# A change to a kernel

A Trainium2 kernel in raw Bass. Each change is traced through the code before it is run; then its result is given, and at the end why.

## The kernel

This version passes the check below. Parts that the changes do not touch are left out, as marked.

~~~python
from contextlib import ExitStack
import numpy as np
import concourse.bass as bass
from concourse import mybir
F32 = mybir.dt.float32
BF16 = mybir.dt.bfloat16
I32 = mybir.dt.int32
ALU = mybir.AluOpType
ACT = mybir.ActivationFunctionType
AX = mybir.AxisListType
P = 128
B, Q = 32, 32
T = B * Q
KEYS = 257
NT = T // P
HB = 512
HALVES = (0, 1)
HD = 8
LN_EPS = 1e-5
SHAPE_SCALE = float(1.0 / np.sqrt(np.float32(HD)))
# ... lines 21 to 23 left out
GROUPS = {"mean": P, "head_mean": HD, "pair_mean": 2 * HD}
# ... lines 25 to 36 left out
WIDX = {n: i for i, n in enumerate([w for w, _ in WEIGHTS] + MORE_WEIGHTS)}
# ... lines 38 to 41 left out
    "L1_xattn_temperature", "L1_xattn_gamma", "L1_attn_b_proj", "L1_attn_b_dwc",
    "L1_ffn_Wout_b", "L3_xattn_b_q", "L3_xattn_b_k", "L3_xattn_b_v", "L3_xattn_b_o",
    "L3_attn_bo", "L3_attn_kln_w", "L3_attn_kln_b", "L3_attn_qln_w", "L3_attn_qln_b", "L3_ffn_bs2",
]
VIDX = {n: i for i, n in enumerate(VECTORS)}
def rope_tables():
    inv_freq = (1.0 / np.float32(10000.0) ** (np.arange(0, HD, 2, dtype=np.float32) / HD)).astype(np.float32)
    pos = np.arange(Q, dtype=np.float32)
    freqs = np.repeat(pos[:, None] * inv_freq[None, :], 2, axis=-1).astype(np.float32)
    sv = ((np.arange(0, HD, 2, dtype=np.float32) + np.float32(0.4 * HD)) / np.float32(1.4 * HD)).astype(np.float32)
    power = ((pos - Q // 2) / np.float32(512.0)).astype(np.float32)
    scale = (sv[None, :] ** power[:, None]).astype(np.float32)
    scale = np.concatenate([scale, scale], axis=-1)
    c, s = np.cos(freqs), np.sin(freqs)
    inv = np.float32(1.0) / scale
    return [x.T.astype(np.float32) for x in (c * scale, s * scale, c * inv, s * inv)]
def constant_blocks():
    p = np.arange(P)[:, None]
    c = np.arange(P)[None, :]
    head, col = p // HD, c // HD
    rot = np.zeros((P, P), np.float32)
    for i in range(0, P, 2):
        rot[i + 1, i] = -1.0
        rot[i, i + 1] = 1.0
    rope = [np.tile(x, (P // HD, 1)) for x in rope_tables()]
    q32 = np.arange(Q)[None, :]
    blocks = {
        "ident": p == c,
        "mean": np.full((P, P), 1.0 / P),
        "in_four": (p % 32) // HD == c // 32,
        "causal_cap": np.where(q32 <= p % 32, BIG, -BIG),
        "causal_keep": (p % 32) <= q32,
        "q_of": p % 32 == q32,
        "own_head": p // 32 == (c % 32) // HD,
        "batch_of": p // 32 == np.arange(4)[None, :],
        "ones": np.ones((P, P)),
        "same_head": head == col,
        "same_batch": p // 32 == c // 32,
        "own_eight": (p % 32) // HD == q32 // HD,
        "head_mean": (head == col) / HD,
        "pair_mean": (p // 16 == c // 16) / 16.0,
        "in_two": (p % 32) // 16 == np.arange(64)[None, :] // 32,
        "rot": rot,
        "rope": np.concatenate(rope, axis=1),
        "until_row": (p // 32 == c // 32) & (p <= c),
        "key_back": np.broadcast_to(np.arange(KEYS)[None, :] - 512.0, (P, KEYS)),
        "slot_iota": np.broadcast_to(np.arange(T)[None, :], (P, T)),
        "slot_of": p + P * np.arange(NT)[None, :],
        "until": p <= c,
        "before16": np.broadcast_to((np.arange(16)[None, :] < np.arange(16)[:, None]).reshape(1, 256), (P, 256)),
        "rest16": np.broadcast_to(15.0 - np.arange(16)[None, :], (P, 16)),
        "in_eight": (p % 64) // HD == np.arange(256)[None, :] // 32,
        "side": np.where(p % 64 >= 32, p % 32 // 12, -1) == np.arange(2)[None, :],
# ... lines 95 to 100 stand in the diff
def part_selectors(n):
    r = np.arange(3 * n)[None, :, None] % n == np.arange(n)[:, None, None]
    return np.ascontiguousarray(np.broadcast_to(r, (n, 3 * n, P))).astype(mybir.dt.np(BF16))
CONST_COLS = {}
_at = 0
for _name, _block in constant_blocks().items():
    CONST_COLS[_name] = (_at, _block.shape[1])
    _at += _block.shape[1]
CONST_WIDTH = _at
EARLY = CONST_COLS["ones"][0]
FAMILIES = {
    "q_projected": [(n, 2) for n in ("l0x_q", "l0a_q", "l1x_qa", "l1f_q", "l2a_q", "l3x_q", "l3a_q")],
    "k_projected": [(n, 2) for n in ("l0x_k", "l0a_k", "l2a_k", "l3a_k")],
# ... lines 114 to 163 left out
    "tokens_placed": [("l1f_lp", 1), ("l2f_disp", 8)],
    "tokens_mixed": [("l1f_r", 2), ("l2f_out", 2)],
    "operands_spread": [("l0a_wide", 4)],
    "second_scores": [("l0b_scores", 4), ("l2x_s", 8)],
    "second_masked": [("l0b_masked", 8), ("l2x_hit", 8)],
    "second_kept": [("l0b_pt", 4), ("l2x_sim", 8)],
    "second_outputs": [("l0b_o", 4), ("l2x_pv", 8)],
    "second_taken": [("l0b_o_read", 4), ("l2x_x", 8)],
    "second_values": [("l0b_vs", 4), ("l2x_hc", 8)],
    "ctx_c0": [("l1x_c0", 64), ("l2x_c0", 64), ("l2f_v0", 32), ("l3x_c0", 64)],
    "ctx_c1": [("l1x_c1", 64), ("l2x_c1", 64), ("l2f_v1", 32), ("l3x_c1", 64)],
    "ctx_c2": [("l1x_c2", 64), ("l2x_c2", 64), ("l2f_v2", 32), ("l3x_c2", 64)],
    "ctx_c3": [("l1x_c3", 64), ("l2x_c3", 64), ("l2f_v3", 32), ("l3x_c3", 64)],
# ... lines 177 to 183 stand in the diff
    _n = 0
    for _name, _count in _members:
        FAMILY[_name] = (_family, _n)
        _n += _count
def build(nc, io):
    ctx = ExitStack()
    with ctx:
        def sb(name, shape, dt=F32):
            return ctx.enter_context(nc.sbuf_tensor(name, shape, dt))
        sems = {}
        def sem(name):
            name = FAMILY.get(name, (name, 0))[0]
            if name not in sems:
                sems[name] = ctx.enter_context(nc.semaphore(name))
            return sems[name]
        def since(name, n):
            return n + FAMILY.get(name, (name, 0))[1]
        ps = ctx.enter_context(nc.psum_tensor("ps", [P, 8, HB], F32))
# ... lines 202 to 206 left out
        SCRATCH = sb("SCRATCH", [P, 6, T])
        A0, A1, A2, A3, A4, A5 = (SCRATCH[:, i, :] for i in range(6))
        TOK = sb("TOK", [P, NT, P])
        CT32 = sb("CT32", [P, B, Q])
        SHARED = sb("SHARED", [P, 12416])
        def part_of_shared(at, pattern, **sizes):
            n = int(np.prod(list(sizes.values())))
            return SHARED[:, at:at + n].rearrange(pattern, **sizes)
        MASKED = part_of_shared(0, "p (b c) -> p b c", b=B, c=P)
        SM = part_of_shared(4096, "p (r h k) -> p r h k", r=2, h=32, k=Q)
        PR = part_of_shared(6144, "p (r h k) -> p r h k", r=2, h=32, k=Q)
        PT = part_of_shared(8192, "p (r c) -> p r c", r=2, c=2 * HB)
        OM = part_of_shared(10240, "p (r c) -> p r c", r=2, c=2 * HB)
        KALL = part_of_shared(0, "p (b k) -> p b k", b=B, k=KEYS)
        QB = part_of_shared(B * KEYS, "p (b c) -> p b c", b=16, c=2 * P)
        DIFF = sb("DIFF", [P, 2, 16, Q])
        ST = sb("ST", [P, 4, 64])
        def cst(name):
            a, n = CONST_COLS[name]
            return CST[:, a:a + n]
# ... lines 227 to 230 left out
        def half(x, h):
            return x[:, h * HB:(h + 1) * HB]
        def tile4(x, t):
            return x[:, t * P:(t + 1) * P].rearrange("p (b q) -> p b q", b=4)
        def over(x, axis, n):
            y = x.unsqueeze(axis)
            shape = list(y.shape)
            shape[axis] = n
            return y.broadcast_to(shape)
# ... lines 240 to 244 left out
        LASTT = sb("LASTT", [P, B])
        MBIAS = sb("MBIAS", [P, KEYS], BF16)
        SELQ = sb("SELQ", [P, 2 * P], BF16)
        MASKI = sb("MASKI", [P, KEYS], I32)
        INVT = sb("INVT", [P, 1])
        HEADS = sb("HEADS", [P, 2, P])
        PX = sb("PX", [P, 2, 4, KEYS])
# ... lines 252 to 258 left out
        def by_columns(pe, out, lhs, rhs):
            for c in range(0, P, 32):
                m = pe.matmul(out[c:c + 32], lhs[:, c:c + 32], rhs, start=True, stop=True)
# ... lines 262 to 281 left out
        def inverse_scalar(act, name, n, mat, bank, eps):
            for h in HALVES:
                act.wait_ge(sem(name + "_var"), since(name + "_var", 2 * n + h + 1))
                w4 = 4 * P // GROUPS[mat]
                act.activation(ROOT[:, h, 0:w4], ps[:, bank + h, 0:w4], ACT.Sqrt, bias=eps).then_inc(sem(name + "_sd"), 1)
# ... lines 287 to 302 left out
        def norm_scalar(act, name, n, xc, sq, mat, eps, bank=0, between=None):
# ... lines 304 to 310 left out
            inverse_scalar(act, name, n, mat, bank + 2, eps)
            if between:
                between(1)
        def norm_vector(dve, name, n, src, xc, sq, mat, out, out_ready, bank=0, between=None):
            for h in HALVES:
                dve.wait_ge(sem(name + "_mean"), since(name + "_mean", 2 * n + h + 1))
                dve.tensor_tensor(half(xc, h), half(src, h), ps[:, bank + h, :], ALU.subtract).then_inc(sem(name + "_xc"), 1)
# ... lines 318 to 322 left out
            for h in HALVES:
                dve.wait_ge(sem(name + "_spread"), since(name + "_spread", 2 * n + h + 1))
                dve.tensor_tensor(half(out, h), half(xc, h), ps[:, bank + h, :], ALU.mult).then_inc(sem(out_ready), 1)
# ... lines 326 to 341 left out
        def spread(pool, name, src, ready, base=0, out=MASKED):
            for t in range(NT):
                if t % 4 == 0:
                    pool.wait_ge(sem(ready), since(ready, base + t // 4 + 1))
                pool.tensor_tensor(out[:, 4 * t:4 * t + 4, :].rearrange("p b (h q) -> p b h q", h=4),
                                   over(tile4(src, t), 2, 4),
                                   over(cst("in_four").rearrange("p (h q) -> p h q", h=4), 1, 4),
# ... lines 349 to 380 left out
        def block_take(dve, name, out, u, width=P):
            n = width // Q
            dve.wait_ge(sem(name + "_o"), since(name + "_o", u + 1))
            own = cst("in_four" if n == 4 else "in_two")
# ... lines 385 to 395 left out
        def block_softmax_vector(dve, name, out):
            for u in range(PAIRS + 2):
# ... lines 398 to 409 left out
                if 1 <= u <= PAIRS:
# ... lines 411 to 422 left out
                    if name == "l2a":
                        two = pr.rearrange("p (h j) k -> p h j k", j=2)
                        diff = DIFF[:, n % 2]
                        dve.scalar_tensor_tensor(out=diff, in0=two[:, :, 1], scalar=NEG_LAMBDA[:], in1=two[:, :, 0],
# ... lines 427 to 440 left out
        VBD = part_of_shared(4096, "p (b c) -> p b c", b=B, c=P)
        SMH = part_of_shared(8192, "p (r c) -> p r c", r=2, c=2 * HB)
        PTH = part_of_shared(10240, "p (r c) -> p r c", r=2, c=2 * HB)
        def heads_values_tensor(pe, bank, src, weight, u):
            own = weight.rearrange("p (g h d) -> p h g d", g=4, h=4)
            for b in range(8):
                n = 8 * u + b
                for h in range(4):
                    m = pe.matmul(ps[32 * h:32 * h + 32, bank, b * Q:(b + 1) * Q], src[:, n * Q:(n + 1) * Q], own[:, h],
                                  start=True, stop=True)
            return m
        def heads_values_scalar(act, out, bank):
            for h in range(4):
                m = act.activation(out.rearrange("p b (g h d) -> p h (b g) d", g=4, d=HD)[:, h],
                                   ps[:, bank, 0:2 * P].rearrange("p (c d) -> p c d", d=HD),
                                   ACT.Copy, scale=cst("batch_of")[:, h:h + 1])
            return m
        def heads_products(pe, masked, other, u, after=None):
            if after is not None:
                for g in range(4):
                    pe.matmul(ps[:, g, 0:2 * P], SELQ[32 * g:32 * g + 32, 0:P], over(after[32 * g:32 * g + 32, :], 1, 8),
                              start=True, stop=False, skip_group_check=True)
            for b in range(8):
                n = 8 * u + b
                for g in range(4):
                    m = pe.matmul(ps[:, g, b * Q:(b + 1) * Q], masked[32 * g:32 * g + 32, n, :],
                                  other[32 * g:32 * g + 32, n * Q:(n + 1) * Q], start=(after is None), stop=True,
                                  skip_group_check=True)
            return m
        def heads_outputs(pe, bank, values, pt):
            for b in range(8):
                for g in range(4):
                    m = pe.matmul(ps[32 * g:32 * g + 32, bank, b * Q:(b + 1) * Q], values[:, b, 32 * g:32 * g + 32],
                                  pt[:, (8 * g + b) * Q:(8 * g + b + 1) * Q], start=True, stop=True)
            return m
        def heads_sums(pe, bank, pt):
            for g in range(4):
                m = pe.matmul(ps[32 * g:32 * g + 32, bank, 2 * P:4 * P], cst("own_head")[:, 0:32], pt[:, g * 2 * P:(g + 1) * 2 * P],
# ... lines 479 to 529 left out
        def l0x_tensor(pe):
# ... lines 531 to 551 left out
            for h in HALVES:
                pe.wait_ge(sem("l0x_y"), since("l0x_y", 2 * h + 2))
                pe.matmul(ps[:, h, :], w("L0_xattn_Wo"), half(A5, h), start=True, stop=True).then_inc(sem("l0x_out"), 1)
        def l0x_scalar(act):
# ... lines 556 to 564 left out
            for h in HALVES:
                act.wait_ge(sem("l0x_q"), since("l0x_q", h + 1))
                act.activation(half(A4, h), ps[:, 6 + h, :], ACT.Copy, scale=SHAPE_SCALE).then_inc(sem("l0x_qc"), 1)
            heads_scalar(act, "l0x", vtile)
        def l0x_vector(dve):
# ... lines 570 to 576 left out
            dve.drain().then_inc(sem("heads_masked"), 1)
            dve.reciprocal(INVT[:], vec("L1_xattn_temperature"))
            dve.wait_ge(sem("heads_folded"), since("heads_folded", 1))
            dve.tensor_copy(WNQ[:], ps[:, 5, 0:P])
            dve.tensor_copy(WNK[:], ps[:, 5, P:2 * P])
            dve.tensor_tensor(BN[:, 0:1], ps[:, 5, 2 * P:2 * P + 1], vec("L1_xattn_bnq"), ALU.add)
            dve.tensor_tensor(BN[:, 1:2], ps[:, 5, 2 * P + 1:2 * P + 2], vec("L1_xattn_bnk"), ALU.add)
            heads_vector(dve, "l0x", A5)
            add_to_residual(dve, "l0x_out", (0, 1), vec("L0_xattn_bo"))
        def l0x_gpsimd(pool):
            pool.wait_ge(sem("ld_cst"), since("ld_cst", 32))
            spread(pool, "l0x", A4, "l0x_qc")
        SQD = float(np.sqrt(np.float32(HD)))
# ... lines 590 to 599 stand in the diff
        PTB = PTXB[:, 0:4 * HB].rearrange("p (r c) -> p r c", r=2)
        RT = sb("RT", [P, 12, P])
        def half_tok(x, h):
            return x[:, 4 * h:4 * h + 4, :].rearrange("p t c -> p (t c)")
        def l0a_tensor(pe):
            def vtile(u):
                if u >= 2:
                    pe.wait_ge(sem("l0a_vs"), since("l0a_vs", u - 1))
                heads_values_tensor(pe, 4 + u % 2, XN, cst("ident"), u).then_inc(sem("l0a_hv"), 1)
            def gates(x, weight, bank, some):
                for t in some:
                    m = by_columns(pe, ps[:, bank, 16 * t:16 * t + 16], x[:, t * P:(t + 1) * P], weight)
                return m
# ... lines 613 to 630 left out
            for h in HALVES:
                for i, x, bank in ((1, A2, 2), (2, TOK[:].rearrange("p t c -> p (t c)"), 0)):
                    pe.wait_ge(sem("l0a_wide"), since("l0a_wide", 2 * h + i))
                    for t in range(4 * h, 4 * h + 4):
                        m = pe.transpose(ps[:, bank + h, t % 4 * P:(t % 4 + 1) * P], x[:, t * P:(t + 1) * P], cst("ident"))
# ... lines 636 to 639 left out
            for u in range(PAIRS + 2):
# ... lines 641 to 652 left out
                if u < PAIRS:
# ... lines 654 to 657 left out
                    heads_products(pe, MASKEDB, A4, u).then_inc(sem("l0b_scores"), 1)
# ... lines 659 to 673 left out
            for h in HALVES:
                pe.wait_ge(sem("l0a_yy"), since("l0a_yy", h + 1))
                pe.matmul(ps[:, h, :], w("L0_attn_cp_w"), half(A5, h), start=True, stop=True).then_inc(sem("l0a_out"), 1)
        def l0a_scalar(act):
# ... lines 678 to 684 left out
            for h in HALVES:
                act.wait_ge(sem("l0a_k2"), since("l0a_k2", h + 1))
                act.activation(half(A5, h), ps[:, h, :], ACT.Sigmoid, bias=K2B[:], scale=K2_SCALE).then_inc(sem("l0a_k2s"), 1)
# ... lines 688 to 701 left out
        def l0a_vector(dve):
            head16 = cst("same_head").rearrange("p (k g) -> p k g", g=HD)[:, :, 0]
# ... lines 704 to 721 left out
            for h in HALVES:
                dve.tensor_scalar(half(A4, h), half(A0, h), 1.0 / SQD, None, ALU.mult)
# ... lines 724 to 728 left out
            def wide(x):
                return x.rearrange("p (c d) -> p c d", d=HD)
            for h in HALVES:
                c = slice(64 * h, 64 * h + 64)
                dve.tensor_tensor(wide(half(A2, h)), over(RT[:, 4, c], 2, HD), over(RT[:, 1, c], 2, HD),
                                  ALU.mult).then_inc(sem("l0a_wide"), 1)
                dve.tensor_copy(wide(half_tok(TOK, h)), over(RT[:, 3, c], 2, HD)).then_inc(sem("l0a_wide"), 1)
# ... lines 736 to 740 left out
            for h in HALVES:
                dve.scalar_tensor_tensor(out=half(A4, h), in0=half(A4, h), scalar=0.02, in1=half(A4, h), op0=ALU.mult,
# ... lines 743 to 755 left out
            for u in range(PAIRS + 2):
# ... lines 757 to 768 left out
                if u >= 2:
                    n = u - 2
                    c = slice(2 * n * P, (2 * n + 2) * P)
                    dve.tensor_copy(batches(A5[:, c])[:, :, 0:1], batches(A2[:, c])[:, :, 0:1])
                    dve.wait_ge(sem("l0b_o"), since("l0b_o", n + 1))
                    dve.tensor_tensor(batches(A5[:, c])[:, :, 1:Q], batches(A2[:, c])[:, :, 1:Q],
# ... lines 775 to 779 left out
        def l0a_gpsimd(pool):
            spread(pool, "l0b", A5, "l0a_k2s", 0, MASKEDB)
# ... lines 782 to 784 left out
        EW = part_of_turns(0, "p (e a n) -> p e a n", e=E0, a=3, n=P)
# ... lines 786 to 822 left out
        def route_tensor(pe, weight, n, bank=0, tiles=range(NT)):
            for t in tiles:
                m = by_columns(pe, ps[:, bank, t * n:(t + 1) * n], XN[:, t * P:(t + 1) * P], weight)
            return m
        def turn_parts_tensor(pe, rows, name, bank=0):
            pe.wait_ge(sem(name + "_parts"), since(name + "_parts", 1))
            for t in range(NT):
                m = pe.matmul(ps[0:rows, bank + t // 4, (t % 4) * P:(t % 4 + 1) * P], PARTS[:, t, 0:rows], IDB[:], start=True, stop=True)
                if t % 4 == 3:
                    m.then_inc(sem(name + "_turned"), 1)
        def turn_parts_scalar(act, rows, name, bank=0):
            for h in HALVES:
                act.wait_ge(sem(name + "_turned"), since(name + "_turned", h + 1))
                act.copy(half(COMBT, h)[0:rows], ps[0:rows, bank + h, :]).then_inc(sem(name + "_combt"), 1)
        LEAD = 6
        def l0f_tensor(pe):
# ... lines 839 to 861 left out
            def down(e):
                for h in HALVES:
# ... lines 864 to 867 left out
                    pe.matmul(ps[:, 6 + h, :], EW[:, e, 2, :], half(UNIT[:, e % UNITS], h), start=(e == 0), stop=(e == E0 - 1),
                              skip_group_check=True).then_inc(sem("l0f_down"), 1)
# ... lines 870 to 985 left out
                    pool.tensor_tensor(half(UNIT[:, e % UNITS], h), half(SILU[:, e % 2], h), half(UP[:, e % 2], h),
                                       ALU.mult).then_inc(sem("l0f_unit"), 1)
        def l0f_sync(sp):
            def experts(k, a, b):
                sp.dma_start(EW[:, a:b].rearrange("p e a n -> p e (a n)"),
                             io["l0f_w"][a:b].rearrange("e p c -> p e c")).then_inc(sem("l0f_w%d" % k), 16)
            sp.wait_ge(sem("x_ready"), since("x_ready", 4))
            experts(0, 0, 2)
            experts(1, 2, 10)
            sp.dma_start(SEL, io["l0f_sel"].rearrange("e p c -> p e c")).then_inc(sem("l0f_sel"), 16)
            sp.wait_ge(sem("l0b_o"), since("l0b_o", PAIRS))
            experts(2, 10, E0)
        RING = 4
        LAG = 6
        CB = PTXB[:].rearrange("p (b k) -> p b k", b=8)
        VALL = part_of_turns(0, "p (b c) -> p b c", b=B, c=2 * P)
        PTX = PTXB[:, 0:4 * HB].rearrange("p (u r c) -> p u r c", u=2, r=2)
        RX = sb("RX", [P, 2, P])
        NEGMAX, NEGROW = RX[:, 0, :], RX[:, 1, :]
        OUTS = PX[:].rearrange("p r g k -> p (r g k)")[:, 0:2 * HB].rearrange("p (r c) -> p r c", r=2)
        SUMS = PX[:].rearrange("p r g k -> p (r g k)")[:, 2 * HB:3 * HB].rearrange("p (r c) -> p r c", r=2)
        QUADS = sb("QUADS", [P, 2, 4, P], BF16)
        ROWS = sb("ROWS", [P, 8, P], BF16)
        MAXP = sb("MAXP", [P, 2, P], BF16)
        MAXR = sb("MAXR", [P, 2, 2 * P], BF16)
        NEGP = sb("NEGP", [P, 3, P], BF16)
        LEFTQ = sb("LEFTQ", [P, 16])
# ... lines 1013 to 1018 stand in the diff
                    sp.wait_ge(sem(n + "_kv"), since(n + "_kv", 2 * (d - RING) + 2))
                r = d % RING
                if n == "l3x" and d < RING:
                    sp.wait_ge(sem("l2f_y"), since("l2f_y", DUOS - RING + 1 + d))
                sp.dma_start(CB[:, 2 * r:2 * r + 2, :], io["ctx"][:, 2 * d:2 * d + 2, :]).then_inc(sem(n + "_c%d" % r), 16)
        def kv_tensor(pe, n, wk, wv, b):
            r, p = b % 8, b % 2
            if p == 0:
                pe.wait_ge(sem(n + "_c%d" % (r // 2)), since(n + "_c%d" % (r // 2), 16 * (b // 8) + 16))
            if b == 0:
                pe.wait_ge(sem(n + "_vlc"), since(n + "_vlc", 1))
            if b >= 2:
                pe.wait_ge(sem(n + "_kev"), since(n + "_kev", b - 1))
            pe.matmul(ps[:, 4 + p, 0:KEYS], wk, CB[:, r, :], start=True, stop=True).then_inc(sem(n + "_k"), 1)
            if b >= 2:
                pe.wait_ge(sem(n + "_vev"), since(n + "_vev", b - 1))
            for c in range(2):
                m = pe.matmul(ps[:, 6 + p, c * P:(c + 1) * P], CB[:, r, c * P:(c + 1) * P], wv, start=True, stop=True)
            m.then_inc(sem(n + "_kv"), 1)
        def kv_scalar(act, n, func, bias, b):
            act.wait_ge(sem(n + "_k"), since(n + "_k", b + 1))
            act.activation(KALL[:, b, :], ps[:, 4 + b % 2, 0:KEYS], func, bias=bias).then_inc(sem(n + "_kev"), 1)
        def kv_vector(dve, n, b):
            dve.wait_ge(sem(n + "_kv"), since(n + "_kv", b + 1))
            dve.tensor_copy(VALL[:, b, :], ps[:, 6 + b % 2, 0:2 * P]).then_inc(sem(n + "_vev"), 1)
        def last_tensor(pe, n, wv, wo, bv):
            pe.matmul(ps[:, 4, 0:B], wv, LASTT[:], start=True, stop=True)
            pe.matmul(ps[:, 4, B:B + 1], wo, vec(bv), start=True, stop=True).then_inc(sem(n + "_vl"), 1)
        def last_vector(dve, n, bo):
            dve.wait_ge(sem(n + "_vl"), since(n + "_vl", 1))
            dve.tensor_copy(VLF[:], ps[:, 4, 0:B])
            dve.tensor_tensor(BO[:], ps[:, 4, B:B + 1], vec(bo), ALU.add)
            dve.drain().then_inc(sem(n + "_vlc"), 1)
        def scores_tensor(pe, n, masked, b):
            pe.wait_ge(sem(n + "_qb"), since(n + "_qb", b // 4 + 1))
            pe.wait_ge(sem(n + "_kev"), since(n + "_kev", b + 1))
            if b >= 1:
                pe.wait_ge(sem(n + "_mx"), since(n + "_mx", b))
            if b >= 5 and b % 4 == 1:
                pe.wait_ge(sem(n + "_ng"), since(n + "_ng", (b - 1) // 4))
            if masked:
                for g in range(4):
                    pe.matmul(ps[:, g, 0:KEYS], SELQ[32 * g:32 * g + 32, 0:P], MBIAS[32 * g:32 * g + 32, :], start=True, stop=False)
            for g in range(4):
                s = g % 2 * P
                m = pe.matmul(ps[:, g, 0:KEYS], QB[32 * g:32 * g + 32, b % 16, s:s + P], KALL[32 * g:32 * g + 32, b, :],
                              start=not masked, stop=True)
            m.then_inc(sem(n + "_a"), 1)
        def scores_vector(dve, n, b):
            dve.wait_ge(sem(n + "_a"), since(n + "_a", b + 1))
            dve.tensor_reduce(NEGMAX[:, 4 * b:4 * b + 4], ps[:, 0:4, 0:KEYS], AX.X, ALU.max, negate=True).then_inc(sem(n + "_mx"), 1)
        def parts_gpsimd(pool, n, k):
            pool.wait_ge(sem(n + "_mx"), since(n + "_mx", 4 * k + 4))
# ... lines 1072 to 1087 left out
        def turn_tensor(pe, n, k):
            pe.wait_ge(sem(n + "_pt"), since(n + "_pt", k + 1))
            pe.wait_ge(sem(n + "_mx"), since(n + "_mx", min(4 * k + 5, B)))
# ... lines 1091 to 1098 left out
        def turned_tensor(pe, n, masked, b):
            pe.wait_ge(sem(n + "_ng"), since(n + "_ng", b // 4 + 1))
            if b == 0:
                pe.wait_ge(sem(n + "_kev"), since(n + "_kev", B))
            else:
                pe.wait_ge(sem(n + "_ex"), since(n + "_ex", b))
            for c in range(2):
                for r in range(2):
                    pe.matmul(ps[:, 4 + r, c * 2 * P:(c + 1) * 2 * P], KALL[64 * r:64 * r + 64, b, c * P:(c + 1) * P],
                              QB[64 * r:64 * r + 64, b % 16, :], start=(c == 0), stop=False, skip_group_check=True)
            if masked:
                for c in range(2):
                    for r in range(2):
                        rows = slice(64 * r, 64 * r + 64)
                        m = pe.matmul(ps[:, 4 + r, c * 2 * P:(c + 1) * 2 * P], QUADS[rows, c, b % 4, :], MAXR[rows, b // 4 % 2, :],
                                      start=False, stop=True, skip_group_check=True)
            else:
                for r in range(2):
                    rows = slice(64 * r + 32, 64 * r + 64)
                    m = pe.matmul(ps[:, 4 + r, :].rearrange("p (c k) -> p c k", c=2), QUADS[rows, 0, b % 4, :],
                                  over(MAXR[rows, b // 4 % 2, :], 1, 2), start=False, stop=True, skip_group_check=True)
            m.then_inc(sem(n + "_st"), 1)
        def turned_scalar(act, n, b):
            act.wait_ge(sem(n + "_st"), since(n + "_st", b + 1))
            if b >= 2:
                act.wait_ge(sem(n + "_od"), since(n + "_od", b - 1))
            act.activation(PTX[:, b % 2], ps[:, 4:6, :], ACT.Exp).then_inc(sem(n + "_ex"), 1)
        def values_tensor(pe, n, b):
            m, s = b // 2, b % 2 * P
            bank = 6 + m % 2
            pe.wait_ge(sem(n + "_ex"), since(n + "_ex", b + 1))
            if b == 0:
# ... lines 1131 to 1151 stand in the diff
            two = SUMS[:, m % 2, :].rearrange("p (x h c) -> p x h c", x=4, h=2)
            pool.tensor_tensor(two, four[:, :, 0:2], four[:, :, 2:4], ALU.add)
            pool.drain()
            pool.tensor_tensor(SCRATCH[:, 3:5, 2 * m * Q:(2 * m + 2) * Q].rearrange("p x (b q) -> p x b q", b=2),
                               two[:, :, 0].rearrange("p (x b) q -> p x b q", x=2),
                               two[:, :, 1].rearrange("p (x b) q -> p x b q", x=2), ALU.add).then_inc(sem(n + "_yo"), 1)
        def spread_gpsimd(pool, n, t):
            if t >= 4:
                pool.wait_ge(sem(n + "_st"), since(n + "_st", 4 * t - 12))
            pool.tensor_tensor(QB[:, 4 * (t % 4):4 * (t % 4) + 4, :].rearrange("p b (h q) -> p b h q", h=8),
                               over(tile4(A1, t), 2, 8), over(cst("in_eight").rearrange("p (h q) -> p h q", h=8), 1, 4),
                               ALU.mult).then_inc(sem(n + "_qb"), 1)
        def product_gpsimd(pool, n):
            pool.wait_ge(sem(n + "_kev"), since(n + "_kev", B))
            pool.tensor_tensor(A0.rearrange("p (b q) -> p b q", q=Q), A1.rearrange("p (b q) -> p b q", q=Q),
                               KALL[:, :, KEYS - 1:KEYS].broadcast_to([P, B, Q]), ALU.mult).then_inc(sem(n + "_pr"), 1)
# ... lines 1168 to 1179 left out
        def last_scores_tensor(pe, n, masked, h):
# ... lines 1181 to 1183 left out
            pe.matmul(ps[:, h, :], cst("same_head"), half(A0, h), start=True, stop=False, skip_group_check=True)
            if masked:
                pe.matmul(ps[:, h, :], MASKL[:], over(SELQ[0:Q, 0:Q], 1, 16), start=False, stop=False, skip_group_check=True)
            out = ps[:, h, :].rearrange("p (o e q) -> p e o q", o=2, e=8)
            for e in range(8):
                for j in range(3):
                    m = pe.matmul(out[:, e], ROWS[:, e, :], NEGP[:, j, 2 * h * Q:(2 * h + 2) * Q].rearrange("p (o q) -> p o q", o=2),
                                  start=False, stop=(e == 7 and j == 2), skip_group_check=True)
            m.then_inc(sem(n + "_ls"), 1)
        def last_scalar(act, n, h):
            act.wait_ge(sem(n + "_ls"), since(n + "_ls", h + 1))
            act.activation(half(A5, h), ps[:, h, :], ACT.Exp).then_inc(sem(n + "_el"), 1)
        def last_gpsimd(pool, n, h):
            pool.wait_ge(sem(n + "_el"), since(n + "_el", h + 1))
            pool.tensor_tensor(half(A1, h).rearrange("p (b q) -> p b q", q=Q), half(A5, h).rearrange("p (b q) -> p b q", q=Q),
                               over(VLF[:, 16 * h:16 * h + 16], 2, Q), ALU.mult).then_inc(sem(n + "_tl"), 1)
        PIECES = ((0, 8), (8, 16), (16, 24), (24, 28), (28, B))
        def finish_vector(dve, n, x):
# ... lines 1202 to 1215 stand in the diff
            pe.wait_ge(sem(n + "_q0"), since(n + "_q0", 2))
            for b in range(*SEGMENTS[2]):
                kv_tensor(pe, n, wk, wv, b)
                if b in EARLY_SCORES:
                    scores_tensor(pe, n, masked, EARLY_SCORES[b])
            turn_tensor(pe, n, 0)
            scores_tensor(pe, n, masked, 5)
            for i in range(B + 1):
                if i < B:
                    turned_tensor(pe, n, masked, i)
                if i % 4 == 3 and i + 1 < B:
                    turn_tensor(pe, n, (i + 1) // 4)
                if i >= 1:
                    values_tensor(pe, n, i - 1)
                if i + LAG < B:
# ... lines 1231 to 1236 stand in the diff
            for i in range(B):
                turned_scalar(act, n, i)
                if i in (27, 28):
                    last_scalar(act, n, i - 27)
        def ctx_vector(dve, n):
            for b in range(*SEGMENTS[2]):
                kv_vector(dve, n, b)
                if b in EARLY_SCORES:
                    scores_vector(dve, n, EARLY_SCORES[b])
            turn_vector(dve, n, 0)
            for i in range(B + 2):
                if i + LAG - 1 < B:
                    scores_vector(dve, n, i + LAG - 1)
                if i % 4 == 3 and i + 1 < B:
# ... lines 1251 to 1258 left out
        def ctx_gpsimd(pool, n):
# ... lines 1260 to 1266 left out
            for i in range(B + 2):
                if i % 4 == 2 and i + 2 < B:
# ... lines 1269 to 1302 left out
        def l1x_vector(dve):
            def kv(segment):
                if segment == 0:
                    last_vector(dve, "l1x", "L1_xattn_bo")
                    dve.tensor_copy(MASKL[:], MBIAS[0:Q, KEYS - 1:KEYS].broadcast_to([Q, P]))
# ... lines 1308 to 1342 left out
        def l1a_tensor(pe):
# ... lines 1344 to 1374 left out
            for h in HALVES:
# ... lines 1376 to 1382 left out
                for t in range(4 * h, 4 * h + 4):
                    for b in range(4):
                        n = (4 * t + b) * Q
                        for g in range(4):
                            m = pe.matmul(ps[32 * g:32 * g + 32, 4 + h, n % HB:n % HB + Q], KVX[:, t, b, g, :], A0[:, n:n + Q],
                                          start=True, stop=True)
                m.then_inc(sem("l1a_num"), 1)
            for h in HALVES:
# ... lines 1391 to 1393 left out
                pe.matmul(out, WCONV[:, 1, :], y, start=True, stop=False, skip_group_check=True)
                pe.matmul(out[:, :, 1:Q], WCONV[:, 0, :], y[:, :, 0:Q - 1], start=False, stop=False, skip_group_check=True)
                pe.matmul(out[:, :, 0:Q - 1], WCONV[:, 2, :], y[:, :, 1:Q], start=False, stop=True,
                          skip_group_check=True).then_inc(sem("l1a_out"), 1)
# ... lines 1398 to 1419 left out
        def l1a_vector(dve):
# ... lines 1421 to 1429 left out
            def heads(x):
                return x.rearrange("p (c d) -> p c d", d=HD)
            for h in HALVES:
                dve.wait_ge(sem("l1a_qkv"), since("l1a_qkv", h + 1))
                for x, at in ((0, P), (1, 0)):
                    dve.tensor_scalar(POS[:, x, 4 * h:4 * h + 4, :], ps[:, 4 - 4 * h:8 - 4 * h, at:at + P], 0.0, 1e-6,
                                      ALU.max, ALU.add).then_inc(sem("l1a_r"), 1)
            for h in HALVES:
# ... lines 1438 to 1445 left out
                dve.tensor_tensor(heads(half_tok(POS[:, 0], h)), heads(cube), over(total, 2, HD), ALU.mult).then_inc(sem("l1a_kf"), 1)
# ... lines 1447 to 1451 left out
            for h in HALVES:
# ... lines 1453 to 1471 left out
                dve.tensor_tensor(heads(cube), heads(cube), over(total, 2, HD), ALU.mult).then_inc(sem("l1a_qf"), 1)
# ... lines 1473 to 1477 left out
        CX = part_of_turns(0, "p (r b k) -> p r b k", r=4, b=4, k=KEYS)
        CTOK = part_of_turns(4 * 4 * KEYS, "p (r b c n) -> p r b c n", r=4, b=4, c=2, n=P)
        SIM = part_of_shared(4104, "p (r k) -> p r k", r=2, k=KEYS)
        HIT = part_of_shared(4618, "p (r k) -> p r k", r=2, k=KEYS)
        HITT = part_of_shared(5646, "p (r c n) -> p r c n", r=2, c=2, n=P)
        FOUND = part_of_shared(6158, "p (r n) -> p r n", r=2, n=P)
        SQC = part_of_shared(10240, "p (r b k) -> p r b k", r=2, b=4, k=KEYS)
# ... lines 1485 to 1495 left out
        def norms_tensor(pe, t, bank):
            pe.wait_ge(sem("l2x_sc"), since("l2x_sc", t + 1))
            for b in range(4):
                m = pe.matmul(ps[32 * b:32 * b + 32, bank, 0:KEYS], cst("ones")[:, 0:32], SQC[:, t % 2, b, :], start=True, stop=True)
            m.then_inc(sem("l2x_np"), 1)
        def roots_scalar(act, t, bank):
            act.wait_ge(sem("l2x_np"), since("l2x_np", t + 1))
            act.activation(RNB[:, t, :], ps[:, bank, 0:KEYS], ACT.Sqrt).then_inc(sem("l2x_nr"), 1)
# ... lines 1504 to 1584 left out
        def l2x_tensor(pe):
            ln_tensor(pe, 6)
            pe.wait_ge(sem("xn_ready"), since("xn_ready", 14))
            for t in range(NT + 2):
                if t < NT:
# ... lines 1590 to 1593 left out
                    for b in range(4):
                        n = (4 * t + b) * Q
                        m = pe.matmul(ps[32 * b:32 * b + 32, p, 0:KEYS], XN[:, n:n + Q], CX[:, t % 4, b, :], start=True, stop=True)
# ... lines 1597 to 1636 left out
        def l2x_vector(dve):
# ... lines 1638 to 1650 left out
            for t in range(NT + 2):
                if t < NT:
# ... lines 1653 to 1657 left out
                    dve.scalar_tensor_tensor(out=sim, in0=ps[:, p, 0:KEYS], scalar=RL[:, t // 4, t % 4:t % 4 + 1], in1=RNB[:, t, :],
# ... lines 1659 to 1667 left out
                if 1 <= t <= NT:
# ... lines 1669 to 1672 left out
                    dve.scalar_tensor_tensor(out=FOUND[:, p, :], in0=LASTB[:, u, :], scalar=HIT[:, p, KEYS - 1:KEYS],
# ... lines 1674 to 1683 left out
        LROW = sb("LROW", [P, 4, HD])
# ... lines 1685 to 1700 left out
        def l2a_scalar(act):
# ... lines 1702 to 1715 left out
            for h in HALVES:
                act.wait_ge(sem("l2a_y"), since("l2a_y", 2 * h + 2))
                act.activation(half(A1, h), half(A4, h), ACT.Square).then_inc(sem("l2a_sq"), 1)
            inverse_scalar(act, "l2a", 0, "pair_mean", 0, EPS[:, 0:1])
        def l2a_vector(dve):
# ... lines 1721 to 1730 left out
            def rotate(x, bank, k, out, done, scale):
                for h in HALVES:
# ... lines 1733 to 1735 left out
                    dve.tensor_tensor(batches(half(out, h)), batches(ps[:, bank + h, :]), over(rope[:, k + 1], 1, 16), ALU.mult)
                    dve.tensor_tensor(batches(half(A5, h)), batches(half(x, h)), over(rope[:, k], 1, 16), ALU.mult)
                    dve.drain()
                    dve.tensor_tensor(half(out, h), half(out, h), half(A5, h), ALU.add)
# ... lines 1740 to 1746 left out
            block_softmax_vector(dve, "l2a", A4)
            inverse_vector(dve, "l2a", 0, A1, "pair_mean")
            for h in HALVES:
                dve.wait_ge(sem("l2a_spread"), since("l2a_spread", h + 1))
                dve.scalar_tensor_tensor(out=half(A0, h), in0=half(A4, h), scalar=1.0 - LAMBDA_INIT, in1=ps[:, 4 + h, :],
# ... lines 1752 to 1757 left out
        DISPATCH = part_of_shared(0, "p (t s) -> p t s", t=NT, s=HB).bitcast(BF16)
        COLLECT = part_of_shared(4096, "p (s t) -> p s t", s=NT, t=HB).bitcast(BF16)
        XPARTS = part_of_shared(8192, "p (r t c) -> p r t c", r=3, t=NT, c=64).bitcast(BF16)
        YPARTS = part_of_shared(9728, "p (r t c) -> p r t c", r=3, t=NT, c=64).bitcast(BF16)
        W8 = part_of_turns(0, "p (r c) -> p r c", r=8, c=1024)
# ... lines 1763 to 1780 left out
        def l2f_tensor(pe):
# ... lines 1782 to 1788 left out
            pe.matmul(ps[:, 1, 0:P], UNTB[:, 0, :], OHB[:], start=True, stop=False, skip_group_check=True)
            for t in range(NT - 1):
                m = pe.matmul(ps[:, 1, 16 * t + 16:P].rearrange("p (t e) -> p t e", e=16), UNTB[:, 1, :],
                              over(OHB[:, 16 * t:16 * t + 16], 1, NT - 1 - t), start=False, stop=(t == NT - 2), skip_group_check=True)
# ... lines 1793 to 1851 left out
        def l2f_scalar(act):
# ... lines 1853 to 1857 left out
            for r in range(1, 3):
                act.wait_ge(sem("l2f_xl"), since("l2f_xl", r))
                act.copy(XPARTS[:, r], as_tiles((A5, A3)[r - 1])).then_inc(sem("l2f_xp"), 1)
# ... lines 1861 to 1875 left out
        def l2f_vector(dve):
            dve.tensor_copy(UNTB[:, 0, :], cst("until"))
            dve.tensor_copy(UNTB[:, 1, :], cst("ones"))
# ... lines 1879 to 1897 left out
            dve.tensor_tensor(as_tiles(A5), ps[:, 4:6, :].rearrange("p h (t c) -> p (h t) c", t=4), XPARTS[:, 0],
# ... lines 1899 to 1913 left out
            for t in range(NT):
                dve.tensor_scalar(DISPATCH[:, t, :], cst("slot_iota"), slot[:, t:t + 1], None,
                                  ALU.is_equal).then_inc(sem("l2f_disp"), 1)
                if t == 3:
                    dve.wait_ge(sem("l2f_xp"), since("l2f_xp", 2))
                    dve.tensor_tensor(as_tiles(A3), as_tiles(A5), XPARTS[:, 1], ALU.subtract).then_inc(sem("l2f_xl"), 1)
# ... lines 1920 to 1922 left out
            for j in range(DUOS):
                left, y = A4[:, 0:P], ps[:, 4 + j % 2, 0:P]
# ... lines 1925 to 1941 left out
        def l2f_sync(sp):
            def load(j, at, name):
                q = j % 4
                sp.dma_start(W8[:, 2 * q:2 * q + 2, at:at + 512],
                             io["l2f_w"][2 * j:2 * j + 2, :, at:at + 512].rearrange("e p c -> p e c")).then_inc(sem("l2f_%s%d" % (name, q)), 16)
# ... lines 1947 to 1989 left out
        def l3a_tensor(pe):
# ... lines 1991 to 2000 left out
            norm_tensor(pe, "hn", 1, A4, A1, "head_mean", "l3a_kc", 0, (4, 2, 4), lambda k: vtile(2 + k))
            pe.wait_ge(sem("l3a_kn"), since("l3a_kn", 2))
            heads_tensor(pe, "l3a", A4, lambda u: None)
            for h in HALVES:
                pe.wait_ge(sem("l3a_y"), since("l3a_y", 2 * h + 2))
                pe.matmul(ps[:, h, :], w("L3_attn_Wo"), half(A5, h), start=True, stop=True).then_inc(sem("l3a_out"), 1)
        def l3a_scalar(act):
# ... lines 2008 to 2014 left out
            for h in HALVES:
                act.wait_ge(sem("l3a_k"), since("l3a_k", h + 1))
                act.copy(half(A4, h), ps[:, 6 + h, :]).then_inc(sem("l3a_kc"), 1)
# ... lines 2018 to 2020 left out
        def l3a_vector(dve):
            ln_vector(dve, 10)
            for n, x, name, scale in ((0, A3, "q", SHAPE_SCALE), (1, A4, "k", None)):
# ... lines 2024 to 2033 left out
            heads_vector(dve, "l3a", A5)
# ... lines 2035 to 2038 left out
        W3 = part_of_turns(0, "p (e c) -> p e c", e=E3 - 1, c=1024)
# ... lines 2040 to 2049 left out
        def l3f_tensor(pe):
# ... lines 2051 to 2069 left out
            def down(n):
                for h in HALVES:
# ... lines 2072 to 2075 left out
                    pe.matmul(ps[:, 6 + h, :], w3(n // 4)[:, 512 + n % 4 * P:512 + (n % 4 + 1) * P], half(UNIT3[:, n % 8], h),
                              start=(n == 0), stop=(n == N3 - 1), skip_group_check=True).then_inc(sem("l3f_down"), 1)
# ... lines 2078 to 2093 left out
            for h in HALVES:
                for k in range(3):
                    pe.matmul(ps[:, 6 + h, :], B2P[:, k, :], half(COMBT, h)[0:3 * E3], start=False, stop=False,
                              skip_group_check=True)
# ... lines 2098 to 2182 left out
        def _(sp):
# ... lines 2184 to 2207 left out
                    part[4](sp)
            sp.wait_ge(sem("x_ready"), since("x_ready", 2 * len(parts) + 2))
            sp.dma_start(io["out"], X[:]).then_inc(sem("stored"), 16)
            sp.wait_ge(sem("stored"), since("stored", 16))
        @block.tensor
        def _(pe):
            for part in parts:
                part[0](pe)
        @block.scalar
        def _(act):
            for part in parts:
                part[1](act)
        @block.vector
# ... lines 2221 to 2226 stand in the diff
            for part in parts:
                part[2](dve)
        @block.gpsimd
        def _(pool):
            for part in parts:
                part[3](pool)
def kernel(**inputs):
    import concourse.bacc as _bacc
    from concourse.bass_utils import run_bass_kernel_spmd as _run
    f = {k: np.asarray(x) for k, x in inputs.items()}
    arrays = {}
    arrays["x"] = f["x"].reshape(T, P).T
    ctx = f["ctx_1024"]
# ... lines 2240 to 2246 left out
    for n in VECTORS:
        x = f[n].reshape(-1)
        if n == "L1_xattn_temperature":
            x = np.repeat(x, HD)
# ... lines 2251 to 2254 left out
    arrays["mask"] = f["mask_1x1xSxS2_ik1"].reshape(Q, KEYS)
    arrays["wnq"] = np.tile(f["L1_xattn_wnq"], (P // HD, P // HD))
    arrays["wnk"] = np.tile(f["L1_xattn_wnk"], (P // HD, P // HD))
    arrays["ctx_tok"] = ctx[:, :2 * P].reshape(B, 2, P, P).transpose(2, 0, 1, 3)
    arrays["ctx_last"] = ctx[:, KEYS - 1].reshape(NT, 4, P).transpose(1, 0, 2).reshape(4, NT * P)
    arrays["ctx_last_t"] = ctx[:, KEYS - 1].T
# ... lines 2261 to 2263 left out
    arrays["lrow"] = np.broadcast_to(lam[None], (P, 4 * HD))
# ... lines 2265 to 2287 left out
    io["last_rows"] = nc.dram_tensor("last_rows", (B, P), F32).ap()
# ... lines 2289 to 2291 left out
    return np.ascontiguousarray(r.results[0]["out_x"].T).reshape(B, Q, P)
~~~

## The check

Each version is built for the chip and then run in the instruction-level simulator with its race detector on. The run must end, and the outputs must be finite and agree with the reference within bounds. A version can fail by a data race, a semaphore race, a deadlock, NaN or inf, wrong values, a read of memory that it has not written, or a refusal by the build. The simulator fills memory that was never written with NaN and refuses most reads of bytes that still belong to an earlier tile.

## Change 1, to the kernel above

~~~diff
--- before.py
+++ after.py
@@ -95,6 +95,8 @@
         "quad_row": np.where((p % 64 >= 32) & (p % 32 < 24), p % 32 % 12 // 3, -1) == np.arange(4)[None, :],
         "eight_row": p % 32 // 4 == np.arange(8)[None, :],
         "head_row": (p // 32 == (c % 32) // HD) & (p % 4 == c // 32),
+        "fours": (p % 32 // HD + 2 * (np.arange(2 * P)[None, :] // P)) % 4 == np.arange(2 * P)[None, :] % P // 32,
+        "other_half": (p // 32 == c // 32) & (p % 32 == (c + 16) % 32),
         "expert_back": np.broadcast_to(np.arange(16)[None, :] - 64.0, (P, 16)),
     }
     return {k: np.ascontiguousarray(v, dtype=np.float32) for k, v in blocks.items()}
@@ -177,7 +179,7 @@
     **{"ctx_" + s: [("l1x_" + s, n), ("l3x_" + s, n)] for s, n in (
         ("k", B), ("kev", B), ("kv", B), ("vev", B), ("vl", 1), ("vlc", 1), ("q0", 2), ("qb", 8), ("a", B), ("mx", B),
         ("pt", 8), ("tu", 8), ("ng", 8), ("st", B), ("ex", B), ("od", B), ("fx", 16), ("yo", 16), ("pr", 1), ("nt", 1),
-        ("ls", 2), ("el", 2), ("tl", 2), ("att", 5))},
+        ("ls", 2), ("el", 2), ("tl", 2), ("dn", 5), ("att", 5))},
 }
 FAMILY = {}
 for _family, _members in FAMILIES.items():
@@ -590,10 +592,11 @@
         K2_SCALE = float(0.02 / np.sqrt(np.float32(P)))
         GB = sb("GB", [P, 2, P // HD])
         K2B = sb("K2B", [P, 1])
-        TURNS = sb("TURNS", [P, 4 * 4 * (KEYS + 2 * P)])
+        TURNS = sb("TURNS", [P, 4 * 4 * (KEYS + 2 * P) + 32])
+        TURN16 = TURNS[:].rearrange("p (g d) -> p g d", d=16)
         def part_of_turns(at, pattern, **sizes):
             n = int(np.prod(list(sizes.values())))
-            return TURNS[:, at:at + n].rearrange(pattern, **sizes)
+            return TURNS[:, 16 + at:16 + at + n].rearrange(pattern, **sizes)
         PTXB = sb("PTXB", [P, 8 * KEYS])
         MASKEDB = part_of_turns(4096, "p (b c) -> p b c", b=B, c=P)
         VBDB = part_of_shared(8192, "p (r b c) -> p r b c", r=2, b=8, c=P)
@@ -1013,6 +1016,10 @@
         MASKL = sb("MASKL", [Q, P], BF16)
         VLF = sb("VLF", [P, B])
         BO = sb("BO", [P, 1])
+        LAST16 = 4 * 4 * (KEYS + 2 * P) // 16 + 1
+        def values_and_ones(b, c, t, u):
+            at = 1 + (2 * b + c) * 8 + 2 * t + u
+            return TURN16[:, at:LAST16 + 1:LAST16 - at] if u == 0 else TURN16[:, 0:at + 1:at]
         def ctx_loads(sp, n):
             for d in range(B // 2):
                 if d >= RING:
@@ -1131,21 +1138,21 @@
                 pe.wait_ge(sem(n + "_vev"), since(n + "_vev", B))
             if b % 2 == 0 and m >= 2:
                 pe.wait_ge(sem(n + "_fx"), since(n + "_fx", m - 1))
-            for x in range(2):
-                for c in range(2):
-                    for g in range(4):
-                        lhs = VALL[:, b, c * P + 32 * g:c * P + 32 * g + 32] if x == 0 else cst("ones")[:, 0:32]
-                        i = pe.matmul(ps[32 * g:32 * g + 32, bank, 2 * x * P + s:2 * x * P + s + P], lhs,
-                                      PTX[:, b % 2, g // 2, c * 2 * P + g % 2 * P:c * 2 * P + g % 2 * P + P],
-                                      start=(s == 0 and x == 0 and c == 0), stop=(c == 1), skip_group_check=True)
+            for c in range(2):
+                for u in range(2):
+                    for t in range(4):
+                        at = c * 2 * P + t % 2 * P + 64 * u
+                        i = pe.matmul(ps[32 * t:32 * t + 32, bank, s + 64 * u:s + 64 * u + 64], values_and_ones(b, c, t, u),
+                                      PTX[:, b % 2, t // 2, at:at + 64],
+                                      start=(s == 0 and c == 0 and u == 0), stop=(c == 1), skip_group_check=True)
             i.then_inc(sem(n + "_od"), 1)
         def values_vector(dve, n, m):
             dve.wait_ge(sem(n + "_od"), since(n + "_od", 2 * m + 2))
             if m >= 2:
                 dve.wait_ge(sem(n + "_yo"), since(n + "_yo", m - 1))
-            dve.tensor_tensor(OUTS[:, m % 2, :].rearrange("p (x c) -> p x c", x=4),
-                              ps[:, 6 + m % 2, :].rearrange("p (x c) -> p x c", x=4),
-                              over(cst("in_four"), 1, 4), ALU.mult).then_inc(sem(n + "_fx"), 1)
+            dve.tensor_tensor(OUTS[:, m % 2, :].rearrange("p (x s c) -> p x s c", x=2, s=2),
+                              over(ps[:, 6 + m % 2, 0:2 * P].rearrange("p (s c) -> p s c", s=2), 1, 2),
+                              over(cst("fours").rearrange("p (x c) -> p x c", x=2), 2, 2), ALU.mult).then_inc(sem(n + "_fx"), 1)
         def values_gpsimd(pool, n, m):
             pool.wait_ge(sem(n + "_fx"), since(n + "_fx", m + 1))
             four = OUTS[:, m % 2, :].rearrange("p (x h c) -> p x h c", x=4, h=4)
@@ -1202,14 +1209,21 @@
             c = slice(PIECES[x][0] * Q, PIECES[x][1] * Q)
             h = PIECES[x][0] // 16
             dve.wait_ge(sem(n + "_el"), since(n + "_el", h + 1))
-            dve.wait_ge(sem(n + "_yo"), since(n + "_yo", PIECES[x][1] // 2))
-            dve.tensor_tensor(A4[:, c], A4[:, c], A5[:, c], ALU.add)
+            dve.wait_ge(sem(n + "_dn"), since(n + "_dn", x + 1))
+            dve.tensor_tensor(A4[:, c], ps[:, 2 + h, c.start % HB:(c.stop - 1) % HB + 1], A5[:, c], ALU.add)
             dve.wait_ge(sem(n + "_tl"), since(n + "_tl", h + 1))
             dve.tensor_tensor(A3[:, c], A3[:, c], A1[:, c], ALU.add)
             dve.drain()
             dve.reciprocal(A4[:, c], A4[:, c])
             dve.drain()
             dve.tensor_tensor(A2[:, c], A3[:, c], A4[:, c], ALU.mult).then_inc(sem(n + "_att"), 1)
+        def sums_tensor(pe, n, x):
+            a, b = PIECES[x][0] * Q, PIECES[x][1] * Q
+            if x == 0:
+                pe.wait_ge(sem(n + "_mx"), since(n + "_mx", B))
+            pe.wait_ge(sem(n + "_yo"), since(n + "_yo", PIECES[x][1] // 2))
+            pe.matmul(ps[:, 2 + a // HB, a % HB:(b - 1) % HB + 1], cst("other_half"), A4[:, a:b],
+                      start=True, stop=True).then_inc(sem(n + "_dn"), 1)
         SEGMENTS = ((0, 12), (12, 24), (24, B))
         EARLY_SCORES = {25: 0, 26: 1, 27: 2, 28: 3, 29: 4}
         def ctx_tensor(pe, n, wk, wv, masked):
@@ -1231,6 +1245,9 @@
                     scores_tensor(pe, n, masked, i + LAG)
                 if i in (27, 28):
                     last_scores_tensor(pe, n, masked, i - 27)
+                if i in (27, 28, 29, 31):
+                    sums_tensor(pe, n, {27: 0, 28: 1, 29: 2, 31: 3}[i])
+            sums_tensor(pe, n, 4)
         def ctx_scalar(act, n, func, bias):
             for b in range(*SEGMENTS[2]):
                 kv_scalar(act, n, func, bias, b)
@@ -2221,6 +2238,7 @@
         def _(dve):
             dve.memset(EPS[:, 0:1], LN_EPS)
             dve.memset(EPS[:, 1:2], 1e-6)
+            dve.memset(TURN16[:, 0:LAST16 + 1:LAST16], 1.0)
             dve.wait_ge(sem("ld_x"), since("ld_x", 16))
             dve.wait_ge(sem("ld_cst"), since("ld_cst", 32))
             dve.drain().then_inc(sem("x_ready"), 2)
~~~

### Trace

1. Hunks in order.
 - `constant_blocks`: adds `fours` [128,256] and `other_half` [128,128], 384 more CST columns.
 - `FAMILIES`: adds `("dn", 5)`, semaphore `ctx_dn`.
 - `TURNS`: 32 columns wider, view `TURN16`, `part_of_turns` shifted by 16.
 - `values_and_ones`: a two-group stationary operand.
 - `values_tensor`: fewer, 64-wide matmuls in banks 6 and 7.
 - `values_vector`: repeats 256 PSUM columns, masks with `fours`.
 - `finish_vector`: waits `_dn` instead of `_yo`, reads banks 2/3.
 - `sums_tensor`: new PE matmul from A4 into banks 2/3.
 - `ctx_tensor`: calls it at i = 27, 28, 29, 31 and after the loop.
 - Vector block: memset of the two end groups.

2. TURNS geometry. The old width is 16*513 = 8208 and the new one 8240, which is 515 groups of 16. Views now start at column 16. CX plus CTOK is 4112+4096 = 8208, ending at 8224, where group 514 starts. VALL ends at 8208. `LAST16` = 513+1 = 514. Printed views leave groups 0 and 514 alone; sizes with E0 and E3 are in left-out lines.

3. Slices. `at` = 1+(2b+c)*8+2t+u. The first is 1: `TURN16[:, 1:515:513]` gives groups 1 and 514. For b=16, c=0, t=1, u=1, `at` = 260 and `0:261:260` gives 0 and 260. The last, b=31, c=1, t=3, u=1, is 512: `0:513:512` gives 0 and 512. With u=0 the largest is 511, step 3, giving 511 and 514; the next would be 517, past stop 515. Every operand is [128,2,16], 32 weights. The largest step is 513*16 = 8208 elements, inside 16 bits, and the partition stays in dim 0. VALL[b,c,16k] lies in group 1+(2b+c)*8+k, so the right values are named.

4. Who writes the ones? `dve.memset(TURN16[:, 0:LAST16 + 1:LAST16], 1.0)` runs before `dve.drain().then_inc(sem("x_ready"), 2)`. The values phase waits `_vev` = B from the Vector queue, whose work comes after that drain. PE therefore reads written bytes.

5. Values matmul. PTX[.., t//2, c*256+t%2*128+64u : +64] holds heads 4t+2u and 4t+2u+1. With u=0, rows 32t..+15 receive values of heads 4t and 4t+1, and rows +16..+31 their denominators. With u=1 the ones come first, then values of heads 4t+2 and 4t+3. The moving width is 64 and the output is [32,64], so shapes agree.

6. Accumulation bits. For b even, c=0, u=0, each t has start=True in its own quadrant and clears the bank there. The u=1 matmul finds clear bits and overwrites columns 64..127. For b odd, columns 128..255 are clear and are overwritten at c=0. At c=1 all add. Does a start come between two open groups of one quadrant? Only (s=0,c=0,u=0) starts, first in each quadrant, so no partial sum is lost.

7. `values_vector`. The input becomes [128,2,2,128] by repetition, the mask [128,2,2,128], and OUTS the same. There is one PSUM input and one SBUF input. For x=0, own head j takes block j: j=0,1 sit in rows 0..15 with u=0 columns, j=2,3 in rows 16..31 with u=1 columns, all values. For x=1, j takes block (j+2)%4: row group 0,1 reads u=1 columns, where its rows hold ones-sums, and 2,3 reads the u=0 sums. OUTS column x*256+s*128+c matches the Pool view x=4, h=4. A3 gets values; A4 gets denominators of the head two away.

8. `other_half` puts out[c] = A4[p] with p%32 = (c+16)%32. Output row of head j takes the row of head (j+2)%4, which holds the denominator of head j. This is symmetric, so lhsT orientation does not matter. The numerator and denominator match.

9. `sums_tensor` ranges are bank 2: 0..256, 256..512; bank 3: 0..256, 256..384, 384..512. `finish_vector` uses h = 0,0,1,1,1 and the same modular slices. Each start clears bits only; the PSUM page of the Trainium skill says data stays, so earlier pieces remain readable.

10. Banks 2 and 3 before first write. Scores are released by `_mx` = B. Does `turn_tensor(7)` at i=27 also leave something there? Scores at b=5 wait `_ng`, so turned rows occupy some bank of 0..3. `last_scores_tensor(0)` runs between on PE and uses NEGP, the maxima of all batches, which suggests its waits cover this read. Its wait lines and the turn banks are left out; nothing printed shows a conflict.

11. A4 ordering. Pool writes the piece before `_yo` (4, 8, 12, 14, 16 times); PE waits exactly that. DVE waits `_dn` x+1 before overwriting A4, so the matmul's read is complete. Dropping the direct `_yo` wait is covered, for A3 too, through dn.

12. Could it lock? dn 1 comes at PE i=27, where `_el` 1 already required `last_scores_tensor(0)`. dn 3 at i=29 needs fx 13; dn 4 at i=31 needs fx 14 and yo 14, the latter waited before as well; dn 5 needs yo 16, as before. mx 32 comes at DVE i=26. The finish placements are left out, but pieces tied to `_el` from PE i=27 and 28 naturally sit after those fx.

13. Bank sharing. Sums 1 writes bank 2 columns 256..512, while DVE may read columns 0..256 for piece 0. No printed wait orders them; the skill's PSUM page says a collision is per bank and quadrant, disjoint columns included. Does it meet in time? ex 28 releases `turned_tensor(28)`: eight to twelve 256-column matmuls, then values 27 and `last_scores_tensor(1)` before sums 1. The same ex 28 precedes one half-bank Exp, `_el` 1, and then a DVE read of 256 columns, likely ahead unless DVE is late. Sums 3 in bank 3 comes two iterations after sums 2. Sums 4 waits yo 16, behind DVE `values_vector(15)` and several Pool ops. Bytes never overlap, but the time margin is not a semaphore.

14. Space and semaphores. Growth is 1536+128 bytes per partition and one semaphore; totals cannot be formed. `dn` has family offset 5 for l3x and only PE increments it, so counts run 1..5 and 6..10.

15. Weighing. Addresses, masks, bits and counts agree. The riskiest access is the PE write beside an unread piece in banks 2 and 3. Its bytes are disjoint and `_dn` orders each read after its own write; no printed wait orders the write after the read of the other piece. A pass is the likelier forecast, with a bank conflict as the main alternative.

Verdict before the run: it passes the check (chance of passing: 70 in 100).

### Result

The version was refused by the build.

~~~text
AssertionError: matmul: the stationary operand (lhsT) lowers to [[8240, 128], [8208, 2], [1, 16]], which must be a [K, M] pattern with exactly one free dimension (got 3 dims including the partition dim); slice or rearrange lhsT so its free dims merge (the compiler back end: "RHS AP can only have one free dimension")
  line 2232, in _: part[0](pe)
  line 1301, in l1x_tensor: ctx_tensor(pe, "l1x", WNK[:], w("L1_xattn_wv"), True)
  line 1243, in ctx_tensor: values_tensor(pe, n, i - 1)
  line 1145, in values_tensor: i = pe.matmul(ps[32 * t:32 * t + 32, bank, s + 64 * u:s + 64 * u + 64], values_and_ones(b, c, t, u),
~~~

## Why change 1 failed

Another version passed the same check. Against the failing version (the hunks that bear on the fault; 3 others are left out):

~~~diff
--- before.py
+++ after.py
@@ -55,6 +55,7 @@
     c, s = np.cos(freqs), np.sin(freqs)
     inv = np.float32(1.0) / scale
     return [x.T.astype(np.float32) for x in (c * scale, s * scale, c * inv, s * inv)]
+SUM_ROW = np.array([16, 17, 14, 15])
 def constant_blocks():
     p = np.arange(P)[:, None]
     c = np.arange(P)[None, :]
@@ -95,8 +97,8 @@
         "quad_row": np.where((p % 64 >= 32) & (p % 32 < 24), p % 32 % 12 // 3, -1) == np.arange(4)[None, :],
         "eight_row": p % 32 // 4 == np.arange(8)[None, :],
         "head_row": (p // 32 == (c % 32) // HD) & (p % 4 == c // 32),
-        "fours": (p % 32 // HD + 2 * (np.arange(2 * P)[None, :] // P)) % 4 == np.arange(2 * P)[None, :] % P // 32,
-        "other_half": (p // 32 == c // 32) & (p % 32 == (c + 16) % 32),
+        "fours": np.where(c2 < P, p % 32 // HD == c2 // 32, p % 32 == SUM_ROW[c2 % P // 32]),
+        "sum_row": (p // 32 == c // 32) & (p % 32 == SUM_ROW[c % 32 // HD]),
         "expert_back": np.broadcast_to(np.arange(16)[None, :] - 64.0, (P, 16)),
     }
     return {k: np.ascontiguousarray(v, dtype=np.float32) for k, v in blocks.items()}
@@ -592,11 +594,10 @@
         K2_SCALE = float(0.02 / np.sqrt(np.float32(P)))
         GB = sb("GB", [P, 2, P // HD])
         K2B = sb("K2B", [P, 1])
-        TURNS = sb("TURNS", [P, 4 * 4 * (KEYS + 2 * P) + 32])
-        TURN16 = TURNS[:].rearrange("p (g d) -> p g d", d=16)
+        TURNS = sb("TURNS", [P, B * 2 * 4 * 34])
         def part_of_turns(at, pattern, **sizes):
             n = int(np.prod(list(sizes.values())))
-            return TURNS[:, 16 + at:16 + at + n].rearrange(pattern, **sizes)
+            return TURNS[:, at:at + n].rearrange(pattern, **sizes)
         PTXB = sb("PTXB", [P, 8 * KEYS])
         MASKEDB = part_of_turns(4096, "p (b c) -> p b c", b=B, c=P)
         VBDB = part_of_shared(8192, "p (r b c) -> p r b c", r=2, b=8, c=P)
@@ -1001,7 +1002,7 @@
         RING = 4
         LAG = 6
         CB = PTXB[:].rearrange("p (b k) -> p b k", b=8)
-        VALL = part_of_turns(0, "p (b c) -> p b c", b=B, c=2 * P)
+        VALL = part_of_turns(0, "p (b x c) -> p b x c", b=B, x=8, c=34)
         PTX = PTXB[:, 0:4 * HB].rearrange("p (u r c) -> p u r c", u=2, r=2)
         RX = sb("RX", [P, 2, P])
         NEGMAX, NEGROW = RX[:, 0, :], RX[:, 1, :]
@@ -1016,10 +1017,6 @@
         MASKL = sb("MASKL", [Q, P], BF16)
         VLF = sb("VLF", [P, B])
         BO = sb("BO", [P, 1])
-        LAST16 = 4 * 4 * (KEYS + 2 * P) // 16 + 1
-        def values_and_ones(b, c, t, u):
-            at = 1 + (2 * b + c) * 8 + 2 * t + u
-            return TURN16[:, at:LAST16 + 1:LAST16 - at] if u == 0 else TURN16[:, 0:at + 1:at]
         def ctx_loads(sp, n):
             for d in range(B // 2):
                 if d >= RING:
@@ -1047,7 +1044,11 @@
             act.activation(KALL[:, b, :], ps[:, 4 + b % 2, 0:KEYS], func, bias=bias).then_inc(sem(n + "_kev"), 1)
         def kv_vector(dve, n, b):
             dve.wait_ge(sem(n + "_kv"), since(n + "_kv", b + 1))
-            dve.tensor_copy(VALL[:, b, :], ps[:, 6 + b % 2, 0:2 * P]).then_inc(sem(n + "_vev"), 1)
+            if b == 0:
+                dve.memset(VALL[:, :, :, 16:18], 1.0)
+            two = ps[:, 6 + b % 2, 0:2 * P].rearrange("p (x u d) -> p x u d", x=8, u=2)
+            dve.tensor_copy(VALL[:, b, :, 0:16], two[:, :, 0])
+            dve.tensor_copy(VALL[:, b, :, 18:34], two[:, :, 1]).then_inc(sem(n + "_vev"), 1)
         def last_tensor(pe, n, wv, wo, bv):
             pe.matmul(ps[:, 4, 0:B], wv, LASTT[:], start=True, stop=True)
             pe.matmul(ps[:, 4, B:B + 1], wo, vec(bv), start=True, stop=True).then_inc(sem(n + "_vl"), 1)
@@ -1142,7 +1143,7 @@
                 for u in range(2):
                     for t in range(4):
                         at = c * 2 * P + t % 2 * P + 64 * u
-                        i = pe.matmul(ps[32 * t:32 * t + 32, bank, s + 64 * u:s + 64 * u + 64], values_and_ones(b, c, t, u),
+                        i = pe.matmul(ps[32 * t:32 * t + 32, bank, s + 64 * u:s + 64 * u + 64], VALL[:, b, 4 * c + t, 2 * u:2 * u + 32],
                                       PTX[:, b % 2, t // 2, at:at + 64],
                                       start=(s == 0 and c == 0 and u == 0), stop=(c == 1), skip_group_check=True)
             i.then_inc(sem(n + "_od"), 1)
@@ -1209,20 +1210,27 @@
             c = slice(PIECES[x][0] * Q, PIECES[x][1] * Q)
             h = PIECES[x][0] // 16
             dve.wait_ge(sem(n + "_el"), since(n + "_el", h + 1))
-            dve.wait_ge(sem(n + "_dn"), since(n + "_dn", x + 1))
-            dve.tensor_tensor(A4[:, c], ps[:, 2 + h, c.start % HB:(c.stop - 1) % HB + 1], A5[:, c], ALU.add)
+            dve.wait_ge(sem(n + "_dn"), since(n + "_dn", SUMS_OF[x] + 1))
+            bank, a, _ = SUMS_AT[SUMS_OF[x]]
+            dve.tensor_tensor(A4[:, c], ps[:, bank, c.start - a * Q:c.stop - a * Q], A5[:, c], ALU.add)
             dve.wait_ge(sem(n + "_tl"), since(n + "_tl", h + 1))
             dve.tensor_tensor(A3[:, c], A3[:, c], A1[:, c], ALU.add)
             dve.drain()
             dve.reciprocal(A4[:, c], A4[:, c])
             dve.drain()
             dve.tensor_tensor(A2[:, c], A3[:, c], A4[:, c], ALU.mult).then_inc(sem(n + "_att"), 1)
-        def sums_tensor(pe, n, x):
-            a, b = PIECES[x][0] * Q, PIECES[x][1] * Q
-            if x == 0:
+        SUMS_AT = ((2, 0, 16), (3, 16, 24), (1, 24, 28), (3, 28, B))
+        SUMS_OF = (0, 0, 1, 2, 3)
+        def sums_tensor(pe, n, y):
+            bank, a, b = SUMS_AT[y]
+            if y == 0:
                 pe.wait_ge(sem(n + "_mx"), since(n + "_mx", B))
-            pe.wait_ge(sem(n + "_yo"), since(n + "_yo", PIECES[x][1] // 2))
-            pe.matmul(ps[:, 2 + a // HB, a % HB:(b - 1) % HB + 1], cst("other_half"), A4[:, a:b],
+            if y == 2:
+                pe.wait_ge(sem(n + "_el"), since(n + "_el", 2))
+            if y == 3:
+                pe.wait_ge(sem(n + "_att"), since(n + "_att", 3))
+            pe.wait_ge(sem(n + "_yo"), since(n + "_yo", b // 2))
+            pe.matmul(ps[:, bank, 0:(b - a) * Q], cst("sum_row"), A4[:, a * Q:b * Q],
                       start=True, stop=True).then_inc(sem(n + "_dn"), 1)
         SEGMENTS = ((0, 12), (12, 24), (24, B))
         EARLY_SCORES = {25: 0, 26: 1, 27: 2, 28: 3, 29: 4}
@@ -2238,7 +2246,6 @@
         def _(dve):
             dve.memset(EPS[:, 0:1], LN_EPS)
             dve.memset(EPS[:, 1:2], 1e-6)
-            dve.memset(TURN16[:, 0:LAST16 + 1:LAST16], 1.0)
             dve.wait_ge(sem("ld_x"), since("ld_x", 16))
             dve.wait_ge(sem("ld_cst"), since("ld_cst", 32))
             dve.drain().then_inc(sem("x_ready"), 2)
~~~

The rule comes from the message: the stationary operand of a matmul must be a [K, M] pattern with exactly one free dimension.

`values_and_ones` takes two separate 16-column groups. For b=0, c=0, t=0, u=0, `at` is 1, so `TURN16[:, at:LAST16 + 1:LAST16 - at]` is `1:515:513`, groups 1 and 514. With 16 columns per group the step is 513 * 16 = 8208, and the pattern is [[8240, 128], [8208, 2], [1, 16]]. The two free dimensions merge only if the step equals 16, which it does not here. The first `pe.matmul` in `values_tensor` is refused.

The repair stores the ones between the two halves of values. `VALL` gets blocks of 34 columns, `dve.memset(VALL[:, :, :, 16:18], 1.0)` fills the middle, and two copies fill 0:16 and 18:34. The operand becomes `VALL[:, b, 4 * c + t, 2 * u:2 * u + 32]`, 32 adjacent columns with one free dimension. The ones then give rows 16 and 17 for u=0, and 14 and 15 for u=1, which is why `SUM_ROW`, `fours` and `sum_row` follow. This cures the cause: the strided operand is gone.

On a chip. The build refuses this version, so no program exists and nothing reaches a chip.

The trace in hindsight. Step 3 went wrong. It computed the refused pattern, "[128,2,16], 32 weights", with step 8208, then tested only the 16-bit step and the partition in dim 0. It assumed that a stationary operand may have two free dimensions like other operands. The old `VALL[:, b, c * P + 32 * g:c * P + 32 * g + 32]` was one run. In the printed matmuls of the passing kernel the multi-dimensional views, such as `own[:, h]`, sit on the moving or the output side. That contrast marked the new operand for a check against the builder's rule.

Step 13 miscounts `turned_tensor`: it issues eight matmuls of 256 columns when masked, otherwise four of those and two of 512. It also calls the Exp of `last_scalar` half-bank, but `ps[:, h, :]` is a whole bank of 512 columns. Step 1 is wrong to call the new matmuls of `values_tensor` fewer: both versions issue 16 per call, and only the width falls, from 128 to 64 columns. Its possible bank conflict was never run, since the build stopped first. The passing version does not have that pair: pieces 0 and 1 share one matmul in bank 2, the next goes to bank 3, and the later write to bank 3 waits for `_att` 3.

To carry over. When a change builds a matmul's stationary operand from separated column groups, write out its lowered pattern and check that all free dimensions merge into one; a legal step size and the right number of weights are not enough.
